# A change to a kernel

A Trainium2 kernel in raw Bass. Each change is traced through the code before it is run; then its result is given, and at the end why.

## The inputs

From the reference program:

~~~python
kernel_name = 'mk_flamingo_gated_d1_seqx_r4_9af99c'
~~~

The reference program's inputs, by name, type and shape:

~~~text
x: float32 [8, 256, 256]
ctx_1024: float32 [8, 120, 256]
g_xattn: float32 [1]
g_ffn: float32 [1]
L0_xattn_W: float32 [256, 256]
L0_xattn_b: float32 [256]
L0_ffn_expert_sel: float32 [64, 256]
L0_ffn_keys: float32 [64, 256, 128]
L0_ffn_values: float32 [64, 128, 256]
~~~

## The kernel

This version passes the check below. Parts that the changes do not touch are left out, as marked.

~~~python
from contextlib import ExitStack
import concourse.bass as bass
from concourse import mybir
from concourse.bass import ds
F32 = mybir.dt.float32
BF16 = mybir.dt.bfloat16
I32 = mybir.dt.int32
U32 = mybir.dt.uint32
ALU = mybir.AluOpType
ACT = mybir.ActivationFunctionType
AX = mybir.AxisListType
P = 128
EPS = 1e-5
TABLES = "natural_log_exp_and_others"
class At:
    def __init__(self, offset, register=None, step=0):
        self.offset, self.register, self.step = offset, register, step
    def __add__(self, n):
        return At(self.offset + n, self.register, self.step)
    def __sub__(self, n):
        return self + -n
    @property
    def value(self):
        return self.offset if self.register is None else self.register * self.step + self.offset
    def div(self, n):
        return At(self.offset // n, self.register, self.step // n)
    def mod(self, n):
        return self.offset % n
def after(engine, semaphore, count, each=1):
    if not isinstance(count, At):
        count = At(count)
    if count.register is None and count.offset <= 0:
        return
    engine.wait_ge(semaphore, count.value * each)
def flamingo_block(nc, x, ctx, g_xattn, g_ffn, w_q, b_q, expert_sel, keys, values, out):
    B, S, D = x.shape
    M = ctx.shape[1]
    E = expert_sel.shape[0]
    F = keys.shape[2]
    K = 4
    N = B * S
    C = D // P
    T = N // P
    TB = S // P
    MS = M + E
    OS = D + E
    W = D + 1
    Q = 4
    H = P // Q
    PITCH = P + N
    NOWHERE = float(1 << 20)
    FR = 2
    FE = 16
# ... lines 54 to 69 stand in the diff
    ADDED = (1, 3, 6, 8, 10, 12, 14)
    LATE = 24
# ... lines 72 to 78 stand in the diff
    out_tiles = out.rearrange("b (p s) d -> p b s d", p=P)
    x_slots = nc.dram_tensor("x_slots", [E * PITCH, W], F32).ap()
    slot_blocks = x_slots.rearrange("(e b r) w -> e b (r w)", e=E, r=FR)
    y_rows = nc.dram_tensor("y_rows", [N * K, D], F32).ap()
    y_tiles = y_rows.rearrange("(t p k) d -> p t (k d)", p=P, k=K)
    with ExitStack() as stack:
        def sb(name, shape, dt=F32):
            return stack.enter_context(nc.sbuf_tensor(name, shape, dt))
        def sem(name):
            return stack.enter_context(nc.semaphore(name))
        bank = stack.enter_context(nc.psum_tensor("bank", [P, 8, 512], F32))
        keys_sb = sb("keys_sb", [P, E * C, F])
        values_sb = sb("values_sb", [P, E, D])
# ... lines 92 to 94 left out
        late_values = values_sb[:].rearrange("p e d -> p (e d)")[:, (E - LATE) * D:]
# ... lines 96 to 105 left out
        hidT = shared[:, 0:2 * RING * P].rearrange("p (u n) -> p u n", u=2 * RING)
        routing = sb("routing", [P, Q * C * F])
        keys_now = [shared[:, 2 * RING * P:2 * RING * P + Q * C * F].rearrange("p (a f) -> p a f", a=Q),
                    routing[:].rearrange("p (a f) -> p a f", a=Q)]
        values_now = sb("values_now", [P, 2, Q, D])
# ... lines 111 to 114 left out
        result_at = by_place[:, 0:TILES + REST * V].bitcast(U32)
# ... lines 116 to 122 left out
        gate_neg = sb("gate_neg", [P, 1])
        ident = sb("ident", [P, P])
        eps_col = sb("eps_col", [P, 1])
        ones_bf = sb("ones_bf", [P, P], BF16)
# ... lines 127 to 137 stand in the diff
        ln1 = sb("ln1", [P, T])
        rstd1 = sb("rstd1", [P, T])
        xT = sb("xT", [P, 2 * RING, D])
        top_dot = sb("top_dot", [P, T])
# ... lines 142 to 153 left out
        quad_out = chosen[:].rearrange("p t k e -> p (t k e)").bitcast(F32).rearrange("p (n f) -> p n f", f=F)
        picked = routing[:, 0:2 * K * E].rearrange("p (t k e) -> p t k e", t=2, k=K)
        own_dot, logit, odds, score = (
            routing[:, (K + n) * 2 * E:(K + n + 1) * 2 * E].rearrange("p (t e) -> p t e", t=2) for n in range(4))
# ... lines 158 to 172 stand in the diff
        rest_rows = sb("rest_rows", [1, SPARE - Q * QUADS], I32)
# ... lines 174 to 179 stand in the diff
        diag = values_sb[:].rearrange("p e d -> p (e d)")[:, 0:len(ADDED) * K * P].rearrange(
            "p (t k n) -> p t k n", t=len(ADDED), k=K)
        pX, pPT, pO, rank_ps = bank[:, 0, 0:D], bank[0:M, 5, 0:P], bank[:, 6, 0:OS], bank[:, 4, 0:E]
# ... lines 183 to 185 left out
        pSel, pBq = bank[:, 1, 256:256 + C * E], bank[:, 1, 0:C]
        def pT(i): return bank[:, i, :]
        def pH(i): return bank[:, (3, 6, 7)[i], 0:2 * P]
# ... lines 189 to 196 stand in the diff
        ident_ok, ident_zero, ones_ok, consts_ok, g_exp, g_own, tanh_ok = (
            sem(n) for n in ("ident_ok", "ident_zero", "ones_ok", "consts_ok", "g_exp", "g_own", "tanh_ok"))
        sel_own, sel_ok, sel_T, selT_ok, bq_T, wsum_ok, bq_ok = (
            sem(n) for n in ("sel_own", "sel_ok", "sel_T", "selT_ok", "bq_T", "wsum_ok", "bq_ok"))
        c_T, c_Tc, c_M, c_Mc, c_B, c_Bc, c_S, c_Sc = (
            sem(f"c_{n}") for n in ("T", "Tc", "M", "Mc", "B", "Bc", "S", "Sc"))
        a_stats, a_var, a_ln, a_std, a_rstd, a_st, a_stc = (
            sem(f"a_{n}") for n in ("stats", "var", "ln", "std", "rstd", "st", "stc"))
        a_T, a_Tc, a_S, a_dot, a_max, a_exp, a_PT, a_PTc, a_inv, a_O, a_x2 = (
            sem(f"a_{n}") for n in ("T", "Tc", "S", "dot", "max", "exp", "PT", "PTc", "inv", "O", "x2"))
        b_own, b_u, b_stats, b_var, b_ln, b_rstd, b_odds, b_score, b_top, b_at, b_hot = (
            sem(f"b_{n}") for n in ("own", "u", "stats", "var", "ln", "rstd", "odds", "score", "top", "at", "hot"))
# ... lines 209 to 226 stand in the diff
            return 0 <= t < T
        own_tiles = [t for t in range(T) if t not in ADDED]
        ALONE_LAST = 3
# ... lines 230 to 234 left out
        def unit_of_batch(b):
            return next(n for n, (first, last) in enumerate(units) if first <= b < last)
        def group_of_tile(t):
            return next(n for n, (first, last) in enumerate(groups) if first <= t < last)
# ... lines 239 to 267 stand in the diff
                used_i[0:1, 1:2], engines=[eng.engine], min_val=0, max_val=REST * V,
                skip_runtime_bounds_check_because="it follows from a sum over experts of ceil((count - P) / H)")[1][0]
        def block_experts(eng, quad, quads):
            experts = nc.values_load_multi_w_load_instructions(
                expert_of[0:1, ds((quad.value) * Q, Q * quads)], engines=[eng.engine], min_val=0, max_val=E - 1,
                skip_runtime_bounds_check_because="they are sums over one expert's number at most")[1]
            return [experts[Q * n:Q * n + Q] for n in range(quads)]
# ... lines 275 to 281 left out
        def _(sp):
# ... lines 283 to 303 left out
            def late_keys_in(first, last):
                sp.dma_start(keys_sb[:, first * C:last * C, :], k_src[:, first * C:last * C, :]).then_inc(late_in, 16)
            def late_values_in(first, last):
                sp.dma_start(values_sb[:, first:last, :], v_src[:, first:last, :]).then_inc(late_in, 16)
            sp.wait_ge(padding_ok, 2)
            for e in range(0, E, FE):
                sp.dma_start(slot_blocks[e:e + FE, 0:P // FR, :].rearrange("e b w -> b e w"),
                             padding[P // 4:P - P // 4].rearrange("b (e w) -> b e w", e=1).broadcast_to([P // FR, FE, FR * W])
                             ).then_inc(padded, 16)
            def rows_at(table, count):
                return nc.values_load_multi_w_load_instructions(
                    table, engines=[sp.engine], min_val=0, max_val=E * PITCH - P,
                    skip_runtime_bounds_check_because="they are slots of the expert or the padding in front")[1]
            def buffer_free(p):
# ... lines 318 to 338 stand in the diff
                        load_last(t, at_rows[e])
                        e += 1
                    else:
                        load_blocks(t, at_rows[q:q + Q])
                        q += Q
            late_keys_in(FREE_KEYS, E)
# ... lines 345 to 358 stand in the diff
                turn_alone(first)
            sp.wait_ge(r_first, 2)
            sp.wait_ge(r_table, 1)
# ... lines 362 to 364 left out
            def turn(p, quad):
                at_rows = rows_at(rest_rows[0:1, ds(((quad - QUADS).value) * Q, Q * V)], Q * V)
# ... lines 367 to 379 left out
            for t in range(T):
                after(sp, yg_in[t % 4], t // 4, 16)
                sp.dma_start(yg[:, t, :], y_tiles[:, t, :]).then_inc(yg_in[t % 4], 16)
            sp.wait_ge(out_done, 16 * (B + 1))
        @block.gpsimd
        def _(pool):
            pool.memset(ident[:], 0.0).then_inc(ident_zero, 1)
            pool.wait_ge(ident_zero, 1)
            pool.affine_select(out=ident[:], in_=ident[:], compare_op=ALU.not_equal, fill=1.0, base=0,
                               pattern=[[-1, P]], channel_multiplier=1).then_inc(ident_ok, 1)
            pool.memset(eps_col[:], EPS).then_inc(consts_ok, 1)
            pool.memset(ones_bf[:], 1.0).then_inc(ones_ok, 1)
# ... lines 392 to 398 stand in the diff
            pool.affine_select(out=before[:], in_=ones_bf[:], compare_op=ALU.is_gt, fill=0.0, base=0,
                               pattern=[[1, P]], channel_multiplier=-1).then_inc(consts_ok, 1)
            pool.affine_select(out=from_[:], in_=ones_bf[:], compare_op=ALU.is_ge, fill=0.0, base=0,
                               pattern=[[-1, P]], channel_multiplier=1).then_inc(consts_ok, 1)
            iota(result_row[:].rearrange("p (t k) -> p t k", k=K), [[P * K, T], [1, K]],
                 channel_multiplier=K).then_inc(consts_ok, 1)
# ... lines 405 to 412 stand in the diff
                pool.wait_ge(p_rows, 2 * (t + 1))
                pool.wait_ge(p_pos, t + 1)
                for k in range(K):
                    pool.indirect_dma_start(
                        x_slots, bass.IndirectOffsetOnAxis(ap=pos_i[:, t * K + k:t * K + k + 1].bitcast(U32), axis=0),
                        rows[:, t % RB * K + k, :], None,
# ... lines 419 to 426 stand in the diff
            for p in range(TILES // 2):
                scatter_results(p)
            used = rest_used(pool)
# ... lines 430 to 433 left out
        def _(pe):
            def context_T(n):
# ... lines 436 to 438 left out
                for c in range(C):
                    for b in range(2):
                        mm = pe.transpose(ctx_ps[:, c * PAIR + b * M:c * PAIR + (b + 1) * M],
# ... lines 442 to 579 left out
            for s in range(FIRST, T + 3):
# ... lines 581 to 595 left out
                if s in STAT_T:
                    stat_T(STAT_T[s])
                if s in CONTEXT_T:
# ... lines 599 to 633 stand in the diff
                after(pe, e_keys, quad + 1, Q)
                for c in range(C):
                    for a in range(Q):
                        at = c * P + a * H
                        mm = pe.matmul(pQ(ring)[a * H:(a + 1) * H, :], xgT[:, 2 * ring + u, at:at + H],
                                       keys_now[quad.mod(2)][:, a, c * F:(c + 1) * F], start=c == 0, stop=c == C - 1,
# ... lines 640 to 646 stand in the diff
                                 start=True, stop=True)
            def result_quad(u, ring, bank_of, quad):
                after(pe, e_values, quad + 1, Q)
                for a in range(Q):
                    mm = pe.matmul(pY(bank_of)[a * H:(a + 1) * H, u * D:(u + 1) * D],
# ... lines 652 to 697 stand in the diff
                after(pe, e_Tc, p + 1, 2)
                for u in range(V):
                    mm = hidden_quad(u, 0, quad + u)
                mm.then_inc(e_H, 2)
                after(pe, e_h, p + 1, 2)
                for u in range(V):
                    mm = result_quad(u, 0, 0, quad + u)
                mm.then_inc(e_Y, 2)
            rest_turns(pe, turn, used)
            pe.transpose(bank[0:M, 0, 0:P], ident[:, 0:M], ident[:]).then_inc(experts_done, 1)
# ... lines 708 to 717 left out
        def _(act):
# ... lines 719 to 839 left out
            for s in range(FIRST, T + 3):
# ... lines 841 to 857 left out
                if s - 1 in CONTEXT_T:
                    context_T(CONTEXT_T[s - 1])
                if s in STAT_T:
# ... lines 861 to 897 stand in the diff
            def turn(p, quad):
                rows_out(p, 0)
                results_out(p, 0)
            rest_turns(act, turn, used)
            for b in range(B):
                for t in range(TB * b, TB * (b + 1)):
                    if t in ADDED:
                        act.wait_ge(y_sum, ADDED.index(t) + 1)
                        act.copy(xs[:, t, :], pSum(ADDED.index(t) % 2)).then_inc(y_added, 1)
# ... lines 907 to 915 left out
        def _(dve):
# ... lines 917 to 1040 left out
            for s in range(FIRST, T + 3):
# ... lines 1042 to 1044 left out
                    row(s - 2)
                if live(s - 3):
                    picks(s - 3)
                if live(s - 2):
# ... lines 1049 to 1054 stand in the diff
                    best_at(s - 2)
                    choose(s - 2)
                if live(s - 1):
                    behind_attention(s - 1)
# ... lines 1059 to 1061 left out
            def own(*instructions):
                for ins in instructions:
                    ins.then_inc(r_own, 1)
                counted[0] += len(instructions)
                dve.wait_ge(r_own, counted[0])
            dve.wait_ge(r_count, 1)
            dve.tensor_scalar(alone_rows[:], rank_ps[0:1, 0:ALONE], float(-P), None, ALU.add).then_inc(r_first, 1)
            dve.tensor_scalar(mixed_rows[:, :, 0:GE], rank_ps[0:1, ALONE:E].rearrange("p (n u) -> p n u", u=GE),
# ... lines 1070 to 1146 stand in the diff
                experts = block_experts(dve, quad, V)
                keep_places(p)
                for u in range(V):
# ... lines 1150 to 1155 left out
            dve.tensor_scalar(gate, gate, gate_neg[:, 0:1], None, ALU.mult).then_inc(gates_ok, 1)
            dve.wait_ge(gates_ok, 1)
# ... lines 1158 to 1191 left out
~~~

## The check

Each version is built for the chip and then run in the instruction-level simulator with its race detector on. The run must end, and the outputs must be finite and agree with the reference within bounds. A version can fail by a data race, a semaphore race, a deadlock, NaN or inf, wrong values, a read of memory that it has not written, or a refusal by the build. The simulator fills memory that was never written with NaN and refuses most reads of bytes that still belong to an earlier tile.

## Change 1, to the kernel above

~~~diff
--- before.py
+++ after.py
@@ -54,16 +54,19 @@
     RB = 5
     R = 10
     ALONE = 40
-    MIXED = "eeqeeqeeeqeeqeeqe" * 2
+    EARLY = 6
+    EARLY_T = 12
+    MIXED = "eeeeqeeeeeqeee" * 2
     GROUPS = 2
-    TILES = ALONE + len(MIXED)
-    QUADS = MIXED.count("q")
+    TILES = EARLY + ALONE + len(MIXED)
+    QUADS = EARLY + MIXED.count("q")
     GE, GQ = (MIXED.count(kind) // GROUPS for kind in "eq")
     V = 2
-    REST = 25
+    REST = 30
     RING = 3
     PAIRS = R // 2
     UNITS = N * K // H - Q * Q
+    PLACES = UNITS + Q * EARLY
     SPARE = Q * (QUADS + REST * V)
     PAIR = 2 * M
     PT = 2 * TB
@@ -72,7 +75,7 @@
     FREE_KEYS, FREE_VALUES = 56, (50, 61)
     LATE_LOADS = 5
     assert (D, M <= P, F, C, TB, E, N * K) == (2 * P, True, P, 2, 2, 64, 8192)
-    assert R == PAIRS * V and TILES % 2 == 0 and REST % PAIRS == 0 and Q * (QUADS + REST * V) >= UNITS
+    assert R == PAIRS * V and TILES % 2 == 0 and REST % PAIRS == 0 and SPARE >= PLACES and EARLY % 2 == 0
     assert ALONE + MIXED.count("e") == E and E - LATE >= ALONE and ALONE % R == 0 and MIXED[:2] == "ee"
     assert MIXED == MIXED[:len(MIXED) // GROUPS] * GROUPS
     x_batches = x.rearrange("b (p s) d -> p b (s d)", p=P)
@@ -127,11 +130,12 @@
         before = sb("before", [P, P], BF16)
         upto = sb("upto", [P, P], BF16)
         from_ = sb("from_", [P, P], BF16)
-        iota_f = sb("iota_f", [P, UNITS])
+        iota_f = sb("iota_f", [P, PLACES])
         region_bf = sb("region_bf", [1, 2, E], BF16)
         over_col = sb("over_col", [E, 1])
+        early_at = sb("early_at", [E, 1])
         expert_col = sb("expert_col", [E, 1])
-        block_off = sb("block_off", [1, UNITS])
+        block_off = sb("block_off", [1, PLACES])
         result_row = sb("result_row", [P, T * K])
         stats1 = sb("stats1", [P, T, 6])
         mv1 = sb("mv1", [P, T, 2])
@@ -158,15 +162,21 @@
         pos_i = sb("pos_i", [P, T * K], I32)
         on_diag = sb("on_diag", [E, E])
         end_at = sb("end_at", [E, 1])
-        count_i = sb("count_i", [E, 2], I32)
-        units_f = sb("units_f", [E, 1])
-        units_bf = sb("units_bf", [E, 1], BF16)
+        count_i = sb("count_i", [E, 4], I32)
+        units_f = sb("units_f", [E, 2])
+        early_f = sb("early_f", [E, 1])
+        units_bf = sb("units_bf", [E, 2], BF16)
         unit_end = sb("unit_end", [E, 1])
         unit_start = sb("unit_start", [E, 1])
+        late_base = sb("late_base", [E, 1])
+        late_end = sb("late_end", [E, 1])
+        late_start = sb("late_start", [E, 1])
         lead = sb("lead", [E, 1])
-        done = sb("done", [E, UNITS])
-        unit_of = sb("unit_of", [E, UNITS])
-        row_f = sb("row_f", [1, UNITS])
+        lead_from = sb("lead_from", [E, 1])
+        done, unit_of = (routing[0:E, n * PLACES:(n + 1) * PLACES] for n in range(2))
+        row_f = sb("row_f", [1, PLACES])
+        early_rows = sb("early_rows", [1, Q * EARLY], I32)
+        early_experts = sb("early_experts", [1, Q * EARLY], I32)
         alone_rows = sb("alone_rows", [1, ALONE], I32)
         mixed_rows = sb("mixed_rows", [1, GROUPS, GE + Q * GQ], I32)
         expert_of = sb("expert_of", [1, SPARE], I32)
@@ -174,6 +184,8 @@
         used_i = sb("used_i", [1, 2], I32)
         turns_i = sb("turns_i", [1, 1], I32)
         xg = rows[:, 0:R, :]
+        keys_early = late_values[:, 0:2 * Q * C * F].rearrange("p (n a f) -> p n a f", n=2, a=Q)
+        assert 2 * Q * C * F <= (FREE_VALUES[0] - E + LATE) * D
         y_sb = rows[:, R:2 * R, 0:D]
         xgT = xT
         yg = keys_sb[:].rearrange("p (t a) f -> p t (a f)", t=T)
@@ -189,8 +201,8 @@
         def pY(i): return bank[:, 4 + i, :]
         def pQ(i): return bank[:, (6, 7, 3)[i], 2 * P:2 * P + F]
         def pSum(i): return bank[:, 6 + i, 0:D]
-        end_ps, total_ps = bank[0:E, 5, 2 * UNITS:2 * UNITS + 1], bank[0:1, 5, 2 * UNITS + 4:2 * UNITS + 5]
-        lead_ps, expert_ps = (bank[0:1, 5, n * UNITS:(n + 1) * UNITS] for n in (0, 1))
+        end_ps, total_ps = bank[0:E, 3, 0:2], bank[0:E, 3, 4:6]
+        lead_ps, expert_ps = bank[0:1, 5, 0:PLACES], bank[0:1, 4, E:E + PLACES]
         ctx_in = [sem(f"ctx_in{i}") for i in range(B // 2)]
         x_in = [sem(f"x_in{i}") for i in range(B)]
         wq_in, bq_in, sel_in, g_in, weights_in = (sem(f"{n}_in") for n in ("wq", "bq", "sel", "g", "weights"))
@@ -209,18 +221,19 @@
         p_R, p_picked, p_pos, p_row, p_rows = (sem(f"p_{n}") for n in ("R", "picked", "pos", "row", "rows"))
         scattered = [sem(f"scattered{i}") for i in range(RB)]
         padding_ok, padded, late_in = sem("padding_ok"), sem("padded"), sem("late_in")
-        r_count, r_own, r_first, r_units, r_end, r_unit, r_block, r_table, gates_ok = (
-            sem(n) for n in ("r_count", "r_own", "r_first", "r_units", "r_end", "r_unit", "r_block", "r_table",
-                             "gates_ok"))
+        r_count, r_own, r_first, r_units, r_end, r_unit, r_block, r_early, r_table, gates_ok = (
+            sem(n) for n in ("r_count", "r_own", "r_first", "r_units", "r_end", "r_unit", "r_block", "r_early",
+                             "r_table", "gates_ok"))
+        r_landed = sem("r_landed")
         e_Q, e_Qc = sem("e_Q"), sem("e_Qc")
-        xg_in, first_in = [sem(f"xg_in{i}") for i in range(PAIRS)], sem("first_in")
+        xg_in = [sem(f"xg_in{i}") for i in range(PAIRS)]
         e_T, e_Tc, e_H, e_h, e_Y, e_y, e_at, e_keys, e_values = (
             sem(f"e_{n}") for n in ("T", "Tc", "H", "h", "Y", "y", "at", "keys", "values"))
         y_out = [sem(f"y_out{i}") for i in range(PAIRS)]
         yg_in = [sem(f"yg_in{i}") for i in range(4)]
         experts_done, diag_ok, y_sum, y_added, y_mixed, out_done = (
             sem(n) for n in ("experts_done", "diag_ok", "y_sum", "y_added", "y_mixed", "out_done"))
-        CONSTS = 11
+        CONSTS = 12
         TABLE = 4
         block = stack.enter_context(nc.Block())
         def live(t):
@@ -239,29 +252,36 @@
         FIRST = 5
         CONTEXT_T, CONTEXT_M, CONTEXT_BS, STAT_T = {8: 3}, {5: 3, 9: 4}, {6: 3, 10: 4}, {6: 3, 10: 4}
         def kind_of(t):
-            return "e" if t < ALONE else MIXED[t - ALONE] if t < TILES else "q"
+            if t < EARLY or t >= TILES:
+                return "q"
+            return "e" if t < EARLY + ALONE else MIXED[t - EARLY - ALONE]
         def expert_at(t):
             return sum(kind_of(s) == "e" for s in range(t))
         def quad_at(t):
             return sum(kind_of(s) == "q" for s in range(t))
         quad_tiles = [t for t in range(TILES) if kind_of(t) == "q"]
-        assert all(t // 2 < u // 2 for t, u in zip(quad_tiles, quad_tiles[1:]))
+        assert all(t // 2 < u // 2 for t, u in zip(quad_tiles[EARLY - 1:], quad_tiles[EARLY:]))
+        EARLY_PAIRS = EARLY // 2
+        def place_in(t):
+            return (t + Q) % R
         def slots_in(p):
             def landed(pair):
-                return sum(16 if kind_of(t) == "e" else 16 * Q for t in (2 * pair, 2 * pair + 1) if t)
+                return sum(16 if kind_of(t) == "e" else 16 * Q for t in (2 * pair, 2 * pair + 1))
             return At(sum(landed(n) for n in range(p.mod(PAIRS), p.offset + 1, PAIRS)), p.register, 2 * 16 * Q)
         def rows_by(p):
-            return min(p + 2 + (p > 1), TILES // 2)
+            return min(p + 2 + (p > EARLY_PAIRS + 1), TILES // 2)
         def hidden_by(p):
-            return min(p + 1 + (p > 2), TILES // 2)
-        def parts_of(p):
-            return [slice(0, 1), slice(1, 2)] if p == 0 else [slice(0, 2)]
-        def place_of(part, ring, last=RING - 1):
-            return last if part.start else ring
+            return min(p + 1 + (p > EARLY_PAIRS + 2), TILES // 2)
         def begun(by, p):
-            return range(by(p - 1) if p or by is rows_by else 0, by(p))
+            return range(by(p - 1) if p > EARLY_PAIRS or by is rows_by else EARLY_PAIRS, by(p))
         def quads_of(p):
             return [(u, 2 * p + u) for u in range(2) if kind_of(2 * p + u) == "q"]
+        def early_block_experts(eng):
+            eng.wait_ge(r_early, 2)
+            experts = nc.values_load_multi_w_load_instructions(
+                early_experts[0:1, 0:Q * EARLY], engines=[eng.engine], min_val=0, max_val=E - 1,
+                skip_runtime_bounds_check_because="they are sums over one expert's number at most")[1]
+            return [experts[Q * n:Q * n + Q] for n in range(EARLY)]
         def rest_used(eng):
             eng.wait_ge(r_table, TABLE)
             return nc.values_load_multi_w_load_instructions(
@@ -318,21 +338,22 @@
                 after(sp, e_T, p - PAIRS + 1, 2)
                 after(sp, e_at, p - PAIRS + 1, 2)
             def load_last(t, first):
-                sp.dma_start(xg[:, t % R, :], x_slots[ds(first, P), :]).then_inc(xg_in[t % R // 2] if t else first_in, 16)
+                sp.dma_start(xg[:, place_in(t), :], x_slots[ds(first, P), :]).then_inc(xg_in[t % R // 2], 16)
             def load_blocks(t, firsts):
                 for a, first in enumerate(firsts):
-                    sp.dma_start(xg[a * H:(a + 1) * H, t % R, :], x_slots[ds(first, H), :]).then_inc(xg_in[t % R // 2], 16)
+                    sp.dma_start(xg[a * H:(a + 1) * H, place_in(t), :], x_slots[ds(first, H), :]).then_inc(xg_in[t % R // 2], 16)
             def turn_alone(first, at_rows=None):
                 at_rows = at_rows or rows_at(alone_rows[0:1, first:first + R], R)
                 for u in range(R):
-                    if u % 2 == 0:
-                        buffer_free(At((first + u) // 2))
-                    load_last(first + u, at_rows[u])
+                    t = EARLY + first + u
+                    if t % 2 == 0:
+                        buffer_free(At(t // 2))
+                    load_last(t, at_rows[u])
             def group_mixed(n):
                 at_rows = rows_at(mixed_rows[0:1, n, :], GE + Q * GQ)
                 e, q = 0, GE
                 each = len(MIXED) // GROUPS
-                for t in range(ALONE + n * each, ALONE + (n + 1) * each):
+                for t in range(EARLY + ALONE + n * each, EARLY + ALONE + (n + 1) * each):
                     if t % 2 == 0:
                         buffer_free(At(t // 2))
                     if kind_of(t) == "e":
@@ -345,14 +366,21 @@
             late_values_in(*FREE_VALUES)
             sp.wait_ge(a_S, T)
             late_keys_in(E - LATE, FREE_KEYS)
+            sp.wait_ge(padded, 16 * E // FE)
+            sp.wait_ge(r_early, 1)
+            blocks = rows_at(early_rows[0:1, 0:Q * EARLY], Q * EARLY)
+            for n in range(RB):
+                sp.wait_ge(scattered[n], 16 * K * len(range(n, EARLY_T + 1, RB)))
+            for t in range(EARLY):
+                load_blocks(t, blocks[Q * t:Q * t + Q])
             sp.wait_ge(a_O, T)
-            sp.wait_ge(padded, 16 * E // FE)
             sp.wait_ge(r_first, 1)
             first_rows = rows_at(alone_rows[0:1, 0:2 * R], 2 * R)
             for n in range(RB):
                 sp.wait_ge(scattered[n], 16 * K * len(range(n, T, RB)))
             for first in range(0, 2 * R, R):
                 turn_alone(first, first_rows[first:first + R])
+            sp.wait_ge(e_H, 2 * 2)
             late_values_in(E - LATE, FREE_VALUES[0])
             late_values_in(FREE_VALUES[1], E)
             for first in range(2 * R, ALONE, R):
@@ -392,7 +420,7 @@
             def iota(out, pattern, base=0, channel_multiplier=0):
                 return pool.iota(out, pattern=pattern, base=base, channel_multiplier=channel_multiplier,
                                  allow_small_or_imprecise_dtypes=True)
-            iota(iota_f[:], [[1, UNITS]]).then_inc(consts_ok, 1)
+            iota(iota_f[:], [[1, PLACES]]).then_inc(consts_ok, 1)
             iota(region_bf[:, 0, :], [[N, E]]).then_inc(consts_ok, 1)
             iota(region_bf[:, 1, :], [[P, E]], base=P).then_inc(consts_ok, 1)
             pool.wait_ge(ones_ok, 1)
@@ -405,8 +433,9 @@
             pool.affine_select(out=upto[:], in_=ones_bf[:], compare_op=ALU.is_ge, fill=0.0, base=0,
                                pattern=[[1, P]], channel_multiplier=-1).then_inc(consts_ok, 1)
             iota(over_col[:], [[0, 1]], base=P + P - (H - 1), channel_multiplier=PITCH).then_inc(consts_ok, 1)
+            iota(early_at[:], [[0, 1]], base=P + P - (H - 1), channel_multiplier=PITCH).then_inc(consts_ok, 1)
             iota(expert_col[:], [[0, 1]], channel_multiplier=1).then_inc(consts_ok, 1)
-            iota(block_off[:], [[-H, UNITS]], base=-P - H).then_inc(consts_ok, 1)
+            iota(block_off[:], [[-H, PLACES]], base=-P - H).then_inc(consts_ok, 1)
             last_slot = pool.to_reg(E * PITCH - 1)
             last_result = pool.to_reg(N * K - 1)
             for t in range(T):
@@ -419,8 +448,8 @@
                         bounds_check=last_slot, oob_is_err=False).then_inc(scattered[t % RB], 16)
             def scatter_results(p):
                 for t in (2 * p, 2 * p + 1):
-                    if p == 0 or t % 2 == 0:
-                        pool.wait_ge(e_y, t + 1 if p == 0 else 2 * (p + 1))
+                    if t % 2 == 0:
+                        pool.wait_ge(e_y, 2 * (p + 1))
                     pool.indirect_dma_start(
                         y_rows, bass.IndirectOffsetOnAxis(ap=result_at[:, t:t + 1], axis=0), y_sb[:, t % R, :], None,
                         bounds_check=last_result, oob_is_err=False).then_inc(y_out[p % PAIRS], 16)
@@ -599,35 +628,35 @@
                     context_T(CONTEXT_T[s])
             pe.wait_ge(p_picked, T)
             choices(T - 1, from_).then_inc(r_count, 1)
-            pe.wait_ge(r_units, 1)
+            pe.wait_ge(r_units, 2)
             pe.matmul(end_ps, upto[0:E, 0:E], units_bf[:], start=True, stop=True).then_inc(r_end, 1)
-            pe.matmul(total_ps, ones_bf[0:E, 0:1], units_bf[:], start=True, stop=True).then_inc(r_end, 1)
-            pe.wait_ge(r_unit, 1)
-            pe.matmul(lead_ps, lead[:], unit_of[:], start=True, stop=True).then_inc(r_block, 1)
-            pe.matmul(expert_ps, expert_col[:], unit_of[:], start=True, stop=True).then_inc(r_block, 1)
+            pe.matmul(total_ps, ones_bf[0:E, 0:E], units_bf[:], start=True, stop=True).then_inc(r_end, 1)
+            for n in range(2):
+                pe.wait_ge(r_unit, 2 * n + 2)
+                pe.matmul(lead_ps, lead[:], unit_of, start=n == 0, stop=False, skip_group_check=True).then_inc(r_block, 1)
+                pe.matmul(expert_ps, expert_col[:], unit_of, start=n == 0, stop=False,
+                          skip_group_check=True).then_inc(r_block, 1)
             pe.wait_ge(weights_in, 16 * 2 * (E - LATE) // 8)
-            def slots_T(p, ring, part=slice(0, 2)):
-                if part.start == 0 and part.stop == 1:
-                    pe.wait_ge(first_in, 16)
-                else:
-                    after(pe, xg_in[p.mod(PAIRS)], slots_in(p))
-                for u in range(part.start, part.stop):
+            def slots_T(p, ring):
+                after(pe, xg_in[p.mod(PAIRS)], slots_in(p))
+                for u in range(2):
                     for c in range(C):
-                        mm = pe.transpose(pT(place_of(part, ring))[:, u * D + c * P:u * D + (c + 1) * P],
-                                          xg[:, 2 * p.mod(PAIRS) + u, c * P:(c + 1) * P], ident[:])
-                mm.then_inc(e_T, part.stop - part.start)
-            def hidden(u, ring, expert, place):
+                        mm = pe.transpose(pT(ring)[:, u * D + c * P:u * D + (c + 1) * P],
+                                          xg[:, place_in(2 * p.mod(PAIRS) + u), c * P:(c + 1) * P], ident[:])
+                mm.then_inc(e_T, 2)
+            def hidden(u, ring, expert):
                 for c in range(C):
-                    mm = pe.matmul(pH(place)[:, u * P:(u + 1) * P], keys_sb[:, expert * C + c, :],
+                    mm = pe.matmul(pH(ring)[:, u * P:(u + 1) * P], keys_sb[:, expert * C + c, :],
                                    xgT[:, 2 * ring + u, c * P:(c + 1) * P], start=c == 0, stop=c == C - 1)
                 return mm
-            def hidden_quad(u, ring, quad):
+            def hidden_quad(u, ring, quad, keys_of=None):
                 after(pe, e_keys, quad + 1, Q)
+                keys_of = keys_now[quad.mod(2)] if keys_of is None else keys_of
                 for a in range(Q):
                     for c in range(C):
                         at = c * P + a * H
                         mm = pe.matmul(pH(ring)[:, u * P + a * H:u * P + (a + 1) * H],
-                                       keys_now[quad.mod(2)][:, a, c * F:(c + 1) * F],
+                                       keys_of[:, a, c * F:(c + 1) * F],
                                        xgT[:, 2 * ring + u, at:at + H], start=c == 0, stop=c == C - 1)
                 return mm
             def quad_rows(u, ring, quad):
@@ -640,7 +669,7 @@
                                        tile_position=(0, a * H))
                 mm.then_inc(e_Q, 1)
             def quad_turned(u, ring, quad):
-                after(pe, e_Qc, quad + 1)
+                after(pe, e_Qc, quad - EARLY + 1)
                 return pe.transpose(pH(ring)[:, u * P:(u + 1) * P], quad_out[:, quad.mod(2), :], ident[:])
             def result(u, ring, bank_of, expert):
                 return pe.matmul(pY(bank_of)[:, u * D:(u + 1) * D], hidT[:, 2 * ring + u, :], values_sb[:, expert, :],
@@ -652,46 +681,61 @@
                                    hidT[:, 2 * ring + u, a * H:(a + 1) * H], values_now[:, quad.mod(2), a, :],
                                    start=True, stop=True, tile_position=(0, a * H))
                 return mm
+            def early_hidden(p):
+                pe.wait_ge(e_Tc, 2 * p + 2)
+                for u in range(2):
+                    quad = 2 * p + u
+                    mm = hidden_quad(u, p, At(quad), keys_early[:, quad - 2, :, :] if quad in (2, 3) else None)
+                mm.then_inc(e_H, 2)
+            def early_results(p):
+                pe.wait_ge(e_h, 2 * p + 2)
+                after(pe, e_y, 2 * (p - 1))
+                for u in range(2):
+                    mm = result_quad(u, p, p % 2, At(2 * p + u))
+                mm.then_inc(e_Y, 2)
             pe.wait_ge(c_Mc, len(units))
             pe.wait_ge(r_table, TABLE)
-            pe.wait_ge(scattered[(T - 1) % RB], 16 * K * len(range((T - 1) % RB, T, RB)))
-            for n in range(4):
-                pe.matmul(bank[:, 7, 0:D], ident[:], values_sb[:, 0, :], start=True, stop=True)
-            def hidden_rows(n, part):
-                if n == ALONE // 2:
+            slots_T(At(0), 0)
+            slots_T(At(1), 1)
+            early_hidden(0)
+            slots_T(At(2), 2)
+            early_hidden(1)
+            early_results(0)
+            early_hidden(2)
+            early_results(1)
+            early_results(2)
+            def hidden_rows(n):
+                if n == (EARLY + ALONE) // 2:
                     pe.wait_ge(late_in, 16 * LATE_LOADS)
-                pe.wait_ge(e_Tc, 2 * n + part.stop)
+                pe.wait_ge(e_Tc, 2 * n + 2)
                 for u, t in quads_of(n):
                     quad_rows(u, n % RING, At(quad_at(t)))
-                for u in range(part.start, part.stop):
+                for u in range(2):
                     t = 2 * n + u
                     if kind_of(t) == "e":
-                        mm = hidden(u, n % RING, expert_at(t), place_of(part, n % RING))
+                        mm = hidden(u, n % RING, expert_at(t))
                 if not quads_of(n):
-                    mm.then_inc(e_H, part.stop - part.start)
+                    mm.then_inc(e_H, 2)
             def quads_turned(n):
                 for u, t in quads_of(n):
                     quad_turned(u, n % RING, At(quad_at(t))).then_inc(e_H, 2)
-            def results(p, part):
-                pe.wait_ge(e_h, 2 * p + part.stop)
-                after(pe, e_y, 2 * (p - 1) if p > 1 else 2 * p)
-                for u in range(part.start, part.stop):
+            def results(p):
+                pe.wait_ge(e_h, 2 * p + 2)
+                after(pe, e_y, 2 * (p - 1))
+                for u in range(2):
                     t = 2 * p + u
-                    mm = (result(u, p % RING, place_of(part, p % 2, 1), expert_at(t)) if kind_of(t) == "e" else
+                    mm = (result(u, p % RING, p % 2, expert_at(t)) if kind_of(t) == "e" else
                           result_quad(u, p % RING, p % 2, At(quad_at(t))))
-                mm.then_inc(e_Y, part.stop - part.start)
-            for part in parts_of(0):
-                slots_T(At(0), 0, part)
-            for p in range(TILES // 2):
+                mm.then_inc(e_Y, 2)
+            slots_T(At(EARLY_PAIRS), 0)
+            for p in range(EARLY_PAIRS, TILES // 2):
                 for n in begun(hidden_by, p):
-                    for part in parts_of(n):
-                        hidden_rows(n, part)
+                    hidden_rows(n)
                 for n in begun(rows_by, p):
                     slots_T(At(n), n % RING)
                 for n in begun(hidden_by, p):
                     quads_turned(n)
-                for part in parts_of(p):
-                    results(p, part)
+                results(p)
             used = rest_used(pe)
             def turn(p, quad):
                 slots_T(p, 0)
@@ -861,37 +905,49 @@
                     deviation(STAT_T[s])
                 if live(s - 1):
                     deviation_behind(s - 1)
-            def rows_out(p, ring, part=slice(0, 2)):
-                if part.stop == 1:
-                    act.wait_ge(e_T, 1)
-                else:
-                    after(act, e_T, p + 1, 2)
-                act.copy(xgT[:, 2 * ring + part.start:2 * ring + part.stop, :].rearrange("p u d -> p (u d)"),
-                         pT(place_of(part, ring))[:, part.start * D:part.stop * D]).then_inc(e_Tc, part.stop - part.start)
+            def rows_out(p, ring):
+                after(act, e_T, p + 1, 2)
+                act.copy(xgT[:, 2 * ring:2 * ring + 2, :].rearrange("p u d -> p (u d)"), pT(ring)).then_inc(e_Tc, 2)
             def quad_rows_out(quad, ring):
-                after(act, e_Q, quad + 1)
+                after(act, e_Q, quad - EARLY + 1)
                 act.copy(quad_out[:, quad.mod(2), :], pQ(ring)).then_inc(e_Qc, 1)
-            def results_out(p, bank_of, part=slice(0, 2)):
-                if part.stop == 1:
-                    act.wait_ge(e_Y, 1)
-                else:
-                    after(act, e_Y, p + 1, 2)
+            def results_out(p, bank_of):
+                after(act, e_Y, p + 1, 2)
                 after(act, y_out[p.mod(PAIRS)], p.div(PAIRS), 2 * 16)
                 n = 2 * p.mod(PAIRS)
-                act.copy(y_sb[:, n + part.start:n + part.stop, :],
-                         pY(place_of(part, bank_of, 1))[:, part.start * D:part.stop * D].rearrange("p (u d) -> p u d", d=D)
-                         ).then_inc(e_y, part.stop - part.start)
-            for part in parts_of(0):
-                rows_out(At(0), 0, part)
-            for p in range(TILES // 2):
+                act.copy(y_sb[:, n:n + 2, :], pY(bank_of).rearrange("p (u d) -> p u d", d=D)).then_inc(e_y, 2)
+            def early_values(quad):
+                for a, expert in enumerate(early_experts_of[quad]):
+                    act.copy(values_now[:, quad % 2, a, :],
+                             values_sb[:, ds(expert, 1), :].rearrange("p a n -> p (a n)")).then_inc(e_values, 1)
+            def rows_landed(t):
+                act.wait_ge(scattered[t % RB], 16 * K * len(range(t % RB, t + 1, RB)))
+            early_experts_of = early_block_experts(act)
+            act.wait_ge(weights_in, 16 * 2 * (E - LATE) // 8)
+            early_values(0)
+            early_values(1)
+            rows_out(At(0), 0)
+            rows_out(At(1), 1)
+            rows_out(At(2), 2)
+            rows_landed(EARLY_T)
+            results_out(At(0), 0)
+            early_values(2)
+            early_values(3)
+            rows_landed(EARLY_T + 1)
+            results_out(At(1), 1)
+            early_values(4)
+            early_values(5)
+            results_out(At(2), 0)
+            rows_landed(EARLY_T + 2)
+            rows_out(At(EARLY_PAIRS), 0)
+            for p in range(EARLY_PAIRS, TILES // 2):
                 for n in begun(hidden_by, p):
                     for u, t in quads_of(n):
                         quad_rows_out(At(quad_at(t)), n % RING)
                 rows_of = list(begun(rows_by, p))
                 for n in rows_of[:1]:
                     rows_out(At(n), n % RING)
-                for part in parts_of(p):
-                    results_out(At(p), p % 2, part)
+                results_out(At(p), p % 2)
                 for n in rows_of[1:]:
                     rows_out(At(n), n % RING)
             used = rest_used(act)
@@ -1049,6 +1105,11 @@
                     best(s - 2)
                 if live(s - 3):
                     places(s - 3)
+                if s - 3 == EARLY_T:
+                    dve.scalar_tensor_tensor(out=on_diag[:], in0=rank_ps[0:E, :], scalar=float(P - (H - 1)),
+                                             in1=ident[0:E, 0:E], op0=ALU.add, op1=ALU.mult).then_inc(r_landed, 1)
+                    dve.wait_ge(r_landed, 1)
+                    dve.tensor_reduce(early_at[0:ALONE], on_diag[0:ALONE, :], AX.X, ALU.add).then_inc(r_landed, 1)
                 if live(s):
                     highest(s)
                 if live(s - 2):
@@ -1070,77 +1131,101 @@
                               float(-P), None, ALU.add).then_inc(r_first, 1)
             own(dve.tensor_tensor(on_diag[:], rank_ps[0:E, :], ident[0:E, 0:E], ALU.mult))
             own(dve.tensor_reduce(end_at[:], on_diag[:], AX.X, ALU.add))
-            own(dve.tensor_scalar(count_i[:, 0:1], end_at[:], over_col[:, 0:1], 0.0, ALU.subtract, ALU.max))
-            own(dve.tensor_scalar(count_i[:, 1:2], count_i[:, 0:1], H.bit_length() - 1, None, ALU.logical_shift_right))
-            dve.tensor_copy(units_bf[:], count_i[:, 1:2]).then_inc(r_units, 1)
-            own(dve.tensor_copy(units_f[:], count_i[:, 1:2]),
+            dve.wait_ge(r_landed, 2)
+            own(dve.tensor_scalar(count_i[:, 0:1], end_at[:], over_col[:, 0:1], 0.0, ALU.subtract, ALU.max),
+                dve.tensor_scalar(count_i[:, 1:2], end_at[:], early_at[:, 0:1], 0.0, ALU.subtract, ALU.max))
+            own(dve.tensor_scalar(count_i[:, 2:4], count_i[:, 0:2], H.bit_length() - 1, None, ALU.logical_shift_right))
+            own(dve.tensor_copy(units_f[:], count_i[:, 2:4]))
+            own(dve.tensor_tensor(early_f[:], units_f[:, 0:1], units_f[:, 1:2], ALU.subtract))
+            dve.tensor_copy(units_bf[:, 0:1], early_f[:]).then_inc(r_units, 1)
+            dve.tensor_copy(units_bf[:, 1:2], units_f[:, 1:2]).then_inc(r_units, 1)
+            dve.wait_ge(r_end, 2)
+            own(dve.tensor_copy(unit_end[:], end_ps[:, 0:1]),
+                dve.tensor_tensor(unit_start[:], end_ps[:, 0:1], early_f[:], ALU.subtract))
+            own(dve.tensor_scalar(done, iota_f[0:E, :], unit_end[:, 0:1], None, ALU.is_ge),
+                dve.tensor_tensor(lead_from[:], unit_start[:], units_f[:, 1:2], ALU.subtract))
+            dve.scalar_tensor_tensor(out=lead[:], in0=lead_from[:], scalar=float(H), in1=end_at[:],
+                                     op0=ALU.mult, op1=ALU.add).then_inc(r_unit, 1)
+            dve.scalar_tensor_tensor(out=unit_of, in0=iota_f[0:E, :], scalar=unit_start[:, 0:1], in1=done,
+                                     op0=ALU.is_ge, op1=ALU.subtract).then_inc(r_unit, 1)
+            own(dve.tensor_scalar(late_base[:], total_ps[:, 0:1], float(Q * EARLY), None, ALU.max),
                 dve.memset(expert_of[:], 0), dve.memset(rest_rows[:], 0))
-            dve.wait_ge(r_end, 2)
-            own(dve.tensor_copy(unit_end[:], end_ps),
-                dve.tensor_tensor(unit_start[:], end_ps, units_f[:], ALU.subtract),
-                dve.tensor_scalar(turns_i[:, 0:1], total_ps, float(Q - 1), None, ALU.add))
-            own(dve.tensor_scalar(done[:], iota_f[0:E, :], unit_end[:, 0:1], None, ALU.is_ge),
-                dve.scalar_tensor_tensor(out=lead[:], in0=unit_start[:], scalar=float(H), in1=end_at[:],
-                                         op0=ALU.mult, op1=ALU.add))
-            dve.scalar_tensor_tensor(out=unit_of[:], in0=iota_f[0:E, :], scalar=unit_start[:, 0:1], in1=done[:],
+            own(dve.tensor_tensor(late_end[:], end_ps[:, 1:2], late_base[:], ALU.add),
+                dve.scalar_tensor_tensor(out=turns_i[:, 0:1], in0=total_ps[0:1, 1:2], scalar=float(Q - 1),
+                                         in1=late_base[0:1, :], op0=ALU.add, op1=ALU.add))
+            own(dve.tensor_tensor(late_start[:], late_end[:], units_f[:, 1:2], ALU.subtract))
+            dve.wait_ge(r_block, 2)
+            own(dve.tensor_tensor(row_f[:, 0:Q * EARLY], lead_ps[:, 0:Q * EARLY], block_off[:, 0:Q * EARLY], ALU.add))
+            dve.tensor_scalar(early_rows[:], row_f[:, 0:Q * EARLY], 0.0, None, ALU.max).then_inc(r_early, 1)
+            dve.tensor_copy(early_experts[:], expert_ps[:, 0:Q * EARLY]).then_inc(r_early, 1)
+            own(dve.tensor_scalar(done, iota_f[0:E, :], late_end[:, 0:1], None, ALU.is_ge))
+            dve.scalar_tensor_tensor(out=lead[:], in0=late_start[:], scalar=float(H), in1=end_at[:],
+                                     op0=ALU.mult, op1=ALU.add).then_inc(r_unit, 1)
+            dve.scalar_tensor_tensor(out=unit_of, in0=iota_f[0:E, :], scalar=late_start[:, 0:1], in1=done,
                                      op0=ALU.is_ge, op1=ALU.subtract).then_inc(r_unit, 1)
-            dve.wait_ge(r_block, 2)
+            dve.wait_ge(r_block, 4)
             own(dve.tensor_tensor(row_f[:], lead_ps, block_off[:], ALU.add))
-            dve.tensor_scalar(mixed_rows[:, :, GE:], row_f[:, 0:Q * QUADS].rearrange("p (n a) -> p n a", a=Q * GQ), 0.0,
+            dve.tensor_scalar(mixed_rows[:, :, GE:],
+                              row_f[:, Q * EARLY:Q * QUADS].rearrange("p (n a) -> p n a", a=Q * GQ), 0.0,
                               None, ALU.max).then_inc(r_table, 1)
-            dve.tensor_scalar(rest_rows[:, 0:UNITS - Q * QUADS], row_f[:, Q * QUADS:UNITS], 0.0, None,
+            dve.tensor_scalar(rest_rows[:, 0:PLACES - Q * QUADS], row_f[:, Q * QUADS:PLACES], 0.0, None,
                               ALU.max).then_inc(r_table, 1)
-            dve.tensor_copy(expert_of[:, 0:UNITS], expert_ps).then_inc(r_table, 1)
+            dve.tensor_copy(expert_of[:, 0:PLACES], expert_ps).then_inc(r_table, 1)
             own(dve.tensor_scalar(used_i[:, 0:1], turns_i[:, 0:1], Q.bit_length() - 1, None, ALU.logical_shift_right))
             dve.tensor_scalar(used_i[:, 1:2], used_i[:, 0:1], float(-QUADS), 0.0, ALU.add, ALU.max).then_inc(r_table, 1)
             own(dve.reciprocal(gate, top[:, :, 0:K]),
                 dve.tensor_scalar(gate_neg[:], gate_tanh[:, 1:2], -1.0, None, ALU.mult))
-            def relu(p, ring, part=slice(0, 2)):
-                if part.stop == 1:
-                    dve.wait_ge(e_H, 1)
-                else:
-                    after(dve, e_H, p + 1, 2)
-                dve.tensor_scalar(hidT[:, 2 * ring + part.start:2 * ring + part.stop, :].rearrange("p u n -> p (u n)"),
-                                  pH(place_of(part, ring))[:, part.start * P:part.stop * P], 0.0, None,
-                                  ALU.max).then_inc(e_h, part.stop - part.start)
-            def keep_places(p, part=slice(0, 2)):
-                if part.stop == 1:
-                    dve.wait_ge(first_in, 16)
-                else:
-                    after(dve, xg_in[p.mod(PAIRS)], slots_in(p))
-                n, each = 2 * p.mod(PAIRS) + part.start, part.stop - part.start
-                dve.tensor_copy(result_at[:, ds(p.value * 2 + part.start, each)].rearrange("p (u a) -> p u a", a=1),
-                                xg[:, n:n + each, D:W]).then_inc(e_at, each)
-            def keys_out(quad, experts):
+            def relu(p, ring):
+                after(dve, e_H, p + 1, 2)
+                dve.tensor_scalar(hidT[:, 2 * ring:2 * ring + 2, :].rearrange("p u n -> p (u n)"),
+                                  pH(ring), 0.0, None, ALU.max).then_inc(e_h, 2)
+            def keep_places(p):
+                after(dve, xg_in[p.mod(PAIRS)], slots_in(p))
+                n = place_in(2 * p.mod(PAIRS))
+                dve.tensor_copy(result_at[:, ds(p.value * 2, 2)].rearrange("p (u a) -> p u a", a=1),
+                                xg[:, n:n + 2, D:W]).then_inc(e_at, 2)
+            def keys_out(quad, experts, keys_of=None):
+                keys_of = keys_now[quad.mod(2)] if keys_of is None else keys_of
                 for a, expert in enumerate(experts):
-                    dve.tensor_copy(keys_now[quad.mod(2)][:, a, :],
+                    dve.tensor_copy(keys_of[:, a, :],
                                     keys_sb[:, ds(expert * C, C), :].rearrange("p c f -> p (c f)")).then_inc(e_keys, 1)
             def values_out(quad, experts):
                 for a, expert in enumerate(experts):
                     dve.tensor_copy(values_now[:, quad.mod(2), a, :],
                                     values_sb[:, ds(expert, 1), :].rearrange("p a n -> p (a n)")).then_inc(e_values, 1)
-            experts = []
-            for p in range(TILES // 2):
+            experts = early_block_experts(dve)
+            dve.wait_ge(weights_in, 16 * 2 * (E - LATE) // 8)
+            dve.wait_ge(a_O, T)
+            keys_out(At(0), experts[0])
+            keys_out(At(1), experts[1])
+            keys_out(At(2), experts[2], keys_early[:, 0, :, :])
+            keys_out(At(3), experts[3], keys_early[:, 1, :, :])
+            keep_places(At(0))
+            relu(At(0), 0)
+            keys_out(At(4), experts[4])
+            keys_out(At(5), experts[5])
+            keep_places(At(1))
+            relu(At(1), 1)
+            keep_places(At(2))
+            relu(At(2), 2)
+            for p in range(EARLY_PAIRS, TILES // 2):
                 for n in range(GROUPS):
-                    if p == quad_tiles[n * GQ] // 2 - 4:
+                    if p == quad_tiles[EARLY + n * GQ] // 2 - 4:
                         if n == 0:
-                            dve.wait_ge(weights_in, 16 * 2 * (E - LATE) // 8)
                             dve.wait_ge(late_in, 16 * LATE_LOADS)
                             dve.wait_ge(r_table, TABLE)
-                        experts += block_experts(dve, At(n * GQ), GQ)
+                        experts += block_experts(dve, At(EARLY + n * GQ), GQ)
                 for n in begun(hidden_by, p):
-                    for part in parts_of(n):
-                        if n == 0:
-                            keep_places(At(0), part)
-                        relu(At(n), n % RING, part)
+                    if n == EARLY_PAIRS:
+                        keep_places(At(n))
+                    relu(At(n), n % RING)
                 for n in begun(rows_by, p):
                     keep_places(At(n))
                 for quad, t in enumerate(quad_tiles):
-                    if t // 2 == p + 4:
+                    if quad >= EARLY and t // 2 == p + 4:
                         keys_out(At(quad), experts[quad])
-                    if t // 2 == p + 2:
-                        if quad >= 2:
-                            dve.wait_ge(e_Y, quad_tiles[quad - 2] // 2 * 2 + 2)
+                    if quad >= EARLY and t // 2 == p + 2:
+                        dve.wait_ge(e_Y, quad_tiles[quad - 2] // 2 * 2 + 2)
                         values_out(At(quad), experts[quad])
             used = rest_used(dve)
             def turn(p, quad):
~~~

### Trace

1. The diff in order.
 - Constants: EARLY=6, EARLY_T=12, a new MIXED, REST=30, PLACES=264.
 - SBUF: iota_f, block_off and row_f widened; early_at, early_f, late_*, lead_from, early_rows and early_experts added; done and unit_of move into `routing`; keys_early aliases late_values.
 - PSUM: end_ps and total_ps go to bank 3, lead_ps to bank 5 columns 0:264, expert_ps to bank 4 columns 64:328.
 - Semaphores: r_early and r_landed added, first_in removed, CONSTS 12.
 - SP: early block loads before the last scatters, place_in rotation, a wait on e_H.
 - Pool: one more iota, a simpler e_y wait.
 - PE: two-pass unit matmuls, early pairs, the scattered wait and the warm-up matmuls removed.
 - ACT: early value copies and rows_landed waits.
 - DVE: a rank snapshot after tile 12, the two-pass table, early keys.

2. Counts. One MIXED half has 12 e and 2 q, so MIXED gives 24 e and 4 q. TILES=6+40+28=74, QUADS=10, GE=12, GQ=2. UNITS=8192/32-16=240, PLACES=264, SPARE=4*(10+60)=280, so the assert holds. The largest rest count is 264/4-10=56, under 60. E=40+24. The constants on Pool are eps, iota_f, two regions, before, from_, result_row, upto, over_col, early_at, expert_col and block_off: 12, equal to CONSTS.

3. Can an early block hold rows that have not landed? The snapshot gives early_at = rank12[e,e]+97. Late units are (end - early_at)>>5, which is ceil((count-count12-128)/32) or 0. With `lead_from = unit_start - late`, row = end-128-32*(L+1+i-unit_start), so early block 0 ends at end-128-32L, at or below the rank after tile 12. A rank that lacks part of tile 12 only lowers early_at and makes L larger, which is safe. Experts 40 to 63 keep the iota value, equal to over_col, so they get zero early units and only weights already loaded are used.

4. Gaps and overflow. late_base = max(total early, 24), so late places start after both. An unused place has lead 0, a negative row, and is clamped to row 0, which is padding. More than 24 early units spill into mixed places and are still legal.

5. Two passes in PSUM. Pass 0 uses start=True in bank 5 and in bank 4; pass 1 uses start=False on the same columns, so the Trainium skill's rule on written bits makes it add. The two unit_of sets are disjoint. Does PE overwrite what DVE still reads? DVE reads lead_ps and expert_ps for the early tables, then raises r_unit to 3 and 4; PE waits for 4. DVE rewrites `lead` and unit_of only after r_block 2. The reads of rank_ps in bank 4 precede r_units. While pass 0 writes banks 5 and 4, DVE reads total_ps in bank 3.

6. Operands. `tensor_tensor(late_end, end_ps[:, 1:2], late_base)` has one PSUM input, and so has turns_i. Outputs of 264 fp32 columns fit a bank. `routing` has 1024 columns; done and unit_of use 528. keys_out(1) overwrites them after DVE waited r_block 4.

7. The snapshot's neighbours. The read of rank_ps sits after places(12) and before choose(13) on DVE. The `before` matmul of tile 13 needs choose(13), which is later in that queue. Could the from_ matmul of tile 12 start once picks(12) has incremented p_picked? The PE lines that would say so are left out; no race can be read from the printed ones.

8. Row buffers. xg uses rows 0 to 9. Early tiles 0 to 5 take place_in = 4 to 9, which are scatter slots t%5 = 1 and 2. Their last tiles are 11 and 12; tiles 13, 14 and 15 use 3, 4 and 0. SP's `range(n, EARLY_T + 1, RB)` covers them. y_sb is rows 10 to 19: pair 0 takes 10 and 11 after rows_landed(12), pairs 1 and 2 take 12 to 15 after rows_landed(13), pair 3 takes 16 and 17 after rows_landed(14). Alone tile 6 lands in place 0 only after all scatters.

9. Early pipeline. PE issues slots_T 0, 1, 2 into banks 0, 1, 2 and hidden into 3, 6, 7. early_hidden(0) needs e_keys 8; early_hidden(1) needs 16, from keys_early; keys_out(4) overwrites keys_now[0] only after relu(0) saw e_H 2. early_results(0) needs e_values 8; ACT copies quads 2 and 3 after e_Y 2, quads 4 and 5 after e_Y 4. early_results(2) reuses bank 4 after e_y 2. No cycle appears: ACT reaches results_out(0) after rows_out(2), whose slots_T(2) precedes early_results(0).

10. e_values has two writers. ACT posts 24; DVE's quad 6 first waits e_Y for quad_tiles[4]=4, thus 6, which follows PE's use of all 24. The increments are ordered.

11. keys_early occupies 2048 floats of experts 40 to 49. SP's late load waits `e_H, 2 * 2`, so quads 2 and 3 have been multiplied. Earlier users of those bytes: DVE waits a_O T. Whether another buffer there also needed the padded wait lies in omitted lines.

12. Main loop. begun at p=3 gives hidden [3] and rows [4], with slots_T(3) printed before the loop; p=4: [4] and [5]; p=5: [5] and [6,7]; p=6: [6,7] and [8]. The late wait is at n=23, tile 46, the first mixed tile. Quads sit at tiles 50, 56, 64, 70; quad 6 has its experts and keys at p=21 and its values at p=23. quad 8 reuses keys slot 0 at p=28, after relu(25). e_Q and e_Qc count from quad-EARLY, as only main quads use them.

13. Loads. xg_in pair p counts 128 for an early pair, 32 for an alone pair; slots_in sums kinds for the same p modulo 5. SP's pair 12 needs e_T 16, which PE reaches without late weights, so the wait on e_H 4 cannot block. result_at grows to 134 columns; the size of by_place is not printed.

14. Removed PE wait on scattered: PE now reads xg after xg_in alone, and SP's loads carry the scatter waits. PE still waits r_table 4, after every DVE read of banks 3, 4 and 5.

15. Weighing. Every visible count and order closes. The riskiest new accesses are the early reads of x_slots during the scatters of tiles 13 to 15, closed by the late-unit arithmetic and the EARLY_T waits, and the rank snapshot, whose partner on PE is not printed. The forecast is a pass, with a data race on hidden lines as the main alternative.

Verdict before the run: it passes the check (chance of passing: 70 in 100).

### Result

The version passed the check. It also gave the right result on a Trainium2 chip.

## Why change 1 passed

A near version failed with a data race:

~~~text
PsumBankConflict: PSUM bank conflict (core 0): PE WRITE(bank) and the earlier DVE READ(bank) both use PSUM bank 5, partitions 0-31, and nothing orders them: the earlier instruction is DVE instruction #275 and engine PE is only synchronized with DVE instructions through #274.
Prior Instruction I-4993 : DVE TensorScalarPtr out=[dt.float32@late_base_set:[[1, 64], [1, 1]]] in=[dt.float32@bank_set+2828:[[4096, 64], [1, 1]], 24] op0=AluOpType.max reverse0=False op1=AluOpType.bypass reverse1=False apply_transpose=False is_tensor_scalar_addr=False is_scalar_tensor_tensor=False is_tensor_tensor_scan=False negate_second_output=False  update:S[r_own]++1
[cut]
~~~

From that version to this one:

~~~diff
--- before.py
+++ after.py
@@ -202,5 +202,5 @@
         def pQ(i): return bank[:, (6, 7, 3)[i], 2 * P:2 * P + F]
         def pSum(i): return bank[:, 6 + i, 0:D]
-        end_ps, total_ps = bank[0:E, 5, PLACES:PLACES + 2], bank[0:E, 5, PLACES + 4:PLACES + 6]
+        end_ps, total_ps = bank[0:E, 3, 0:2], bank[0:E, 3, 4:6]
         lead_ps, expert_ps = bank[0:1, 5, 0:PLACES], bank[0:1, 4, E:E + PLACES]
         ctx_in = [sem(f"ctx_in{i}") for i in range(B // 2)]
~~~

The weak place is the unit table. The near version kept `end_ps` and `total_ps` in bank 5, beside `lead_ps`. PE waits for `r_unit` 2 and then writes `lead_ps`. DVE raises `r_unit` to 2 with its first `unit_of` write, and its next instruction reads `total_ps[:, 0:1]` for `late_base`.

The message fits. Offset 2828 is 5*512 + 268, and 268 is `PLACES + 4`. The scalar 24 is `float(Q * EARLY)`. PE is ordered only through #274, likely that `unit_of` write, and #275 is the `late_base` read. The PE instruction is cut off; it is likely the first `lead_ps` matmul. The columns are disjoint, yet the PSUM page of the Trainium skill counts two engines in one bank and quadrant as a collision, whatever the address.

Here `end_ps, total_ps = bank[0:E, 3, 0:2], bank[0:E, 3, 4:6]` puts the late reads in bank 3 while PE writes banks 5 and 4. The next printed PE write to bank 3 is `early_hidden(0)`, behind `pe.wait_ge(r_table, TABLE)`, whose increments DVE issues after the `late_base`, `late_end` and `turns_i` reads. The `lead_ps` and `expert_ps` reads for the early tables precede `r_unit` 3, and PE's second pass waits for 4.

The trace in hindsight. The forecast was right. Step 5 decided it: during pass 0 "DVE reads total_ps in bank 3", with the second pass behind `r_unit` 4; step 14 adds that `r_table` 4 follows every DVE read of banks 3, 4 and 5.

Step 11 is false in "experts 40 to 49": `keys_early` takes 2*4*2*128 = 2048 floats, which at D = 256 is 8 experts, 40 to 47. The assert allows 2560 floats, 10 experts.

Step 7 (the `from_` matmul of tile 12), step 11 (earlier users of those bytes) and step 13 (the size of `by_place`) rested on left-out lines. The pass shows no race, no bad read and no refusal there.

To carry over. When a unit table gains a second pass, list the DVE reads of PSUM that come after the increment that releases PE, and check that the released matmuls write no bank and quadrant still being read, even at other columns.
